# A change to a kernel

A Trainium2 kernel in Tile. Each change is traced through the code before it is run; then its result is given, and at the end why.

## The inputs

From the reference program:

~~~python
kernel_name = 'mk_gnn_preln_d1_gnn_r8_bad59f'
def setup_inputs(seed: int=0):
    np.random.seed(seed)
    _w = jnp.asarray
    def _rec_inputs():
        import jax
        import jax.numpy as jnp
        _gk = jax.random.key(seed)
        x = -0.0003713 + 1 * jax.random.normal(jax.random.fold_in(_gk, 1), (12500, 256), jnp.float32)
        src = jax.random.randint(jax.random.fold_in(_gk, 2), (200000,), 0, 12500, jnp.int32)
        dst = jnp.minimum((12500 * jax.random.uniform(jax.random.fold_in(_gk, 3), (200000,)) ** 2.0).astype(jnp.int32), 99999)
        _o = jnp.argsort(dst, stable=True)
        src = src[_o]
        dst = dst[_o]
        return (x, src, dst)
    x, src, dst = _rec_inputs()
    def _L0_gnn_setup():
        import jax, jax.numpy as jnp
        import numpy as np
        N, HID, HEADS = (6250, 256, 8)
        D = HID // HEADS
        E = 100000
        def _gnn_layer(x, edge_index, Wq, bq, Wk, bk, Wv, bv, Wskip, bskip, gamma, beta):
            n = x.shape[0]
            src, dst = (edge_index[0], edge_index[1])
            q = (x @ Wq + bq).reshape(n, HEADS, D)
            k = (x @ Wk + bk).reshape(n, HEADS, D)
            v = (x @ Wv + bv).reshape(n, HEADS, D)
            logits = jnp.einsum('ehd,ehd->eh', q[dst], k[src]) / jnp.sqrt(jnp.float32(D))
            seg_max = jax.ops.segment_max(logits, dst, num_segments=n)
            expv = jnp.exp(logits - seg_max[dst])
            denom = jax.ops.segment_sum(expv, dst, num_segments=n)
            attn = expv / denom[dst]
            agg = jax.ops.segment_sum(attn[:, :, None] * v[src], dst, num_segments=n)
            out = agg.reshape(n, HID) + (x @ Wskip + bskip)
            h = jax.nn.gelu(out, approximate=False)
            y = x + h
            mu = jnp.mean(y, axis=-1, keepdims=True)
            var = jnp.var(y, axis=-1, keepdims=True)
            return (y - mu) / jnp.sqrt(var + 1e-05) * gamma + beta
        key = jax.random.key(seed)
        ks = jax.random.split(key, 12)
        s = 0.02
        x = jax.random.normal(ks[0], (N, HID), dtype=jnp.float32)
        edge_index = jax.random.randint(ks[1], (2, E), 0, N, dtype=jnp.int64)
        Wq = jax.random.normal(ks[2], (HID, HID), dtype=jnp.float32) * s
        bq = jnp.zeros((HID,), dtype=jnp.float32)
        Wk = jax.random.normal(ks[3], (HID, HID), dtype=jnp.float32) * s
        bk = jnp.zeros((HID,), dtype=jnp.float32)
        Wv = jax.random.normal(ks[4], (HID, HID), dtype=jnp.float32) * s
        bv = jnp.zeros((HID,), dtype=jnp.float32)
        Wskip = jax.random.normal(ks[5], (HID, HID), dtype=jnp.float32) * s
        bskip = jnp.zeros((HID,), dtype=jnp.float32)
        gamma = jnp.ones((HID,), dtype=jnp.float32)
        beta = jnp.zeros((HID,), dtype=jnp.float32)
        return {'x': x, 'edge_index': edge_index, 'Wq': Wq, 'bq': bq, 'Wk': Wk, 'bk': bk, 'Wv': Wv, 'bv': bv, 'Wskip': Wskip, 'bskip': bskip, 'gamma': gamma, 'beta': beta}
    _L0_gnn_all = _L0_gnn_setup()
    _L0_gnn_in = {k: v for k, v in _L0_gnn_all.items() if k in ('Wq', 'bq', 'Wk', 'bk', 'Wv', 'bv', 'Wskip', 'bskip', 'gamma', 'beta')}
    del _L0_gnn_all
    return {'x': x, 'src': src, 'dst': dst, 'L0_gnn_Wq': _L0_gnn_in['Wq'], 'L0_gnn_bq': _L0_gnn_in['bq'], 'L0_gnn_Wk': _L0_gnn_in['Wk'], 'L0_gnn_bk': _L0_gnn_in['bk'], 'L0_gnn_Wv': _L0_gnn_in['Wv'], 'L0_gnn_bv': _L0_gnn_in['bv'], 'L0_gnn_Wskip': _L0_gnn_in['Wskip'], 'L0_gnn_bskip': _L0_gnn_in['bskip'], 'L0_gnn_gamma': _L0_gnn_in['gamma'], 'L0_gnn_beta': _L0_gnn_in['beta']}
~~~

## The kernel

This version passes the check below. Parts that the changes do not touch are left out, as marked.

~~~python
import math
from contextlib import ExitStack
import concourse.bass as bass
import concourse.tile as tile
from concourse import mybir
from concourse._compat import with_exitstack
from concourse.bass import ds
from concourse.masks import make_identity
F32 = mybir.dt.float32
BF16 = mybir.dt.bfloat16
I32 = mybir.dt.int32
AF = mybir.ActivationFunctionType
OP = mybir.AluOpType
AX = mybir.AxisListType
SP = mybir.EngineType.SP
PSUM = bass.MemoryType.PSUM
DRAM = bass.MemoryType.DRAM
P = 128
HEADS = 8
BIG = 1.0e38
OFF = 1 << 20
EPS = 1e-5
S = 8
K = 3
CH = K * P
WN = 64
NARROW = {0: 0, 2: 32, 1: 64, 3: 96}
WNN = 32
# ... lines 29 to 35 left out
def gnn_kernel(ctx: ExitStack, tc: tile.TileContext, x, src, dst, Wq, bq, Wk, bk, Wv, bv,
               Wskip, bskip, gamma, beta, out):
    nc = tc.nc
    N, HID = x.shape
    E = src.shape[0]
    D = HID // HEADS
    KC = HID // P
    SUMS = HEADS * (D + 1)
    KV = 2 * HID
    NBLK = N // P + 1
    NP = NBLK * P
    NB = next(n for n in (7, 6, 5, 4, 3, 2, 1) if NBLK % n == 0)
    assert HID % P == 0 and NP + P <= OFF and NBLK <= P and N > P
    dram = ctx.enter_context(tc.tile_pool(name="dram", bufs=1, space=DRAM))
# ... lines 50 to 56 stand in the diff
    w_q = consts.tile([P, KC, HID], F32, name="w_q")
    one_row = consts.tile([3, P], BF16, name="one_row")
    b_q3 = consts.tile([3, 2, HID], BF16, name="b_q3")
    b_s3 = consts.tile([3, 2, HID], BF16, name="b_s3")
    nc.vector.memset(one_row, 1.0)
    gam = consts.tile([P, HID], F32, name="gam")
    b_o3 = consts.tile([3, 2, HID], BF16, name="b_o3")
    eps = consts.tile([P, 1], F32, name="eps")
    nc.vector.memset(eps, EPS)
    def weights(t, w):
# ... lines 67 to 70 left out
    def pieces(b3, b, scale):
        with tc.tile_pool(name="pcs", bufs=1) as pool:
# ... lines 73 to 94 left out
        ps = psum.tile([P, KC, P], F32, name="ps_t")
# ... lines 96 to 109 left out
    def project():
        last, turned, products = None, None, []
        def behind(ins, other):
            tc.add_manual_dep(ins.ins, other.ins.name, mybir.DependencyInfo(
# ... lines 114 to 118 left out
        with tc.tile_pool(name="proj_c", bufs=1) as cpool, \
                tc.tile_pool(name="proj", bufs=2) as pool, \
                tc.tile_pool(name="proj_ps", bufs=2, space=PSUM) as psum:
            def load(b0, n):
                xt = pool.tile([P, 6, HID], F32, name="x_in", bufs=3)[:, :n, :]
                blocks = min(n, N // P - b0)
# ... lines 125 to 137 left out
            for t, w in ((w_kv[:, :, :HID], Wk), (w_kv[:, :, HID:], Wv)):
                weights(t, w)
            x_in.append(load(starts[1], sizes[1]))
            for t, a in ((b_kv[:, :HID], bk), (b_kv[:, HID:], bv)):
                rows(t, a)
            def prepare(g):
                nonlocal last
                n = sizes[g]
                if g + 2 < len(sizes):
                    x_in.append(load(starts[g + 2], sizes[g + 2]))
                xt = x_in[g]
                st = pool.tile([P, 6, 6], F32, name="st")
                mv = pool.tile([P, 6, 2], F32, name="mv")[:, :n, :]
                for b in range(n):
                    ins = nc.vector.bn_stats(st[:, b, :], xt[:, b, :])
                    if 0 < g < 4:
# ... lines 154 to 160 stand in the diff
                    behind(ins, turned)
                nc.vector.reciprocal(nr[:, :, 1], sd)
                last = nc.vector.scalar_tensor_tensor(nr[:, :, 0], mv[:, :, 0], -1.0, nr[:, :, 1],
                                                      op0=OP.mult, op1=OP.mult)
                h = pool.tile([P, 6, HID], F32, name="h", bufs=3)[:, :n, :]
# ... lines 166 to 172 stand in the diff
                    ready[g + 1] = prepare(g + 1)
                if g == 4:
                    make_near(tc, near, near_n, lambda ins: behind(ins, last))
                if g == 3:
                    for ins in [rows(gam, gamma)] + \
                            [weights(t, w) for t, w in ((w_q, Wq), (w_s, Wskip))]:
                        behind(ins, products[-1])
                    qscale = 1.0 / math.sqrt(D)
                    nc.vector.tensor_scalar(w_q, w_q, qscale, None, op0=OP.mult)
                    pieces(b_q3, bq, qscale)
                    pieces(b_s3, bskip, 1.0)
                    pieces(b_o3, beta, 1.0)
# ... lines 185 to 191 stand in the diff
                    ps_kv = psum.tile([P, 2 * HID], F32, name="ps_kv", bufs=4)
                    for c in range(KC):
                        ins = nc.tensor.matmul(ps_kv, hT[:, c, :], w_kv[:, c, :], start=c == 0,
# ... lines 195 to 201 stand in the diff
                    ready[g + 1] = prepare(g + 1)
        return products
    def queries(q_tab):
        with tc.tile_pool(name="qry", bufs=2) as pool, \
                tc.tile_pool(name="qry_ps", bufs=2, space=PSUM) as psum:
            for b in range(NBLK):
                h = pool.tile([P, HID], F32, name="h_q")
                nc.sync.dma_start(h, h_tab[b * P:(b + 1) * P, :])
                hT, _ = transposed(pool, psum, h)
                ps = psum.tile([P, HID], F32, name="ps_q")
                nc.tensor.matmul(ps, one_row, b_q3[:, 0, :], start=True, stop=False)
                for c in range(KC):
                    nc.tensor.matmul(ps, hT[:, c, :], w_q[:, c, :], start=False,
                                     stop=c == KC - 1)
# ... lines 216 to 232 stand in the diff
            for c in range(KC):
                nc.tensor.matmul(ps, hT[:, c, :], w_s[:, c, :], start=c == 0, stop=c == KC - 1)
            nc.vector.tensor_tensor(o[:, b, :], ps, o[:, b, :], op=OP.add)
        nc.scalar.activation(o, o, AF.Gelu)
        nc.vector.tensor_add(o, o, h)
        mean = pool.tile([P, n], F32, name="mean2")
        rstd = pool.tile([P, n], F32, name="rstd2")
        norm_stats(pool, o, mean, rstd)
        nm = pool.tile([P, n], F32, name="nm2")
        nc.vector.scalar_tensor_tensor(nm, mean, -1.0, rstd, op0=OP.mult, op1=OP.mult)
        for b in range(n):
            nc.scalar.activation(o[:, b, :], o[:, b, :], AF.Identity, scale=rstd[:, b:b + 1],
                                 bias=nm[:, b:b + 1])
        nc.vector.tensor_mul(o, o, gam[:, None, :].to_broadcast([P, n, HID]))
        nc.gpsimd.tensor_add(xt, xt, bet[:, None, :].to_broadcast([P, n, HID]))
        nc.vector.tensor_add(o, o, xt)
    LEN = -(-E // S)
    NST = -(-(LEN + LEN // 128) // (CH - 1))
# ... lines 251 to 255 left out
    NSLOT = (NBLK + S - 1) // 2 * 2
    assert NSLOT <= P
    pl = ctx.enter_context(tc.tile_pool(name="plan", bufs=1))
# ... lines 259 to 261 left out
    slot_row = pl.tile([1, NSLOT // 2, 4], I32, name="slot_row")
    near = pl.tile([6 * S, S * WN], BF16, name="near")
    near_n = pl.tile([6 * S, 4 * WNN + 4 * WN], BF16, name="near_n")
    e_tab = dram.tile([NST, 6 * S, CH], BF16, name="e_tab")
    pen_tab = dram.tile([NST, 2, S, CH + 1], F32, name="pen_tab")
    with tc.tile_pool(name="pln", bufs=1) as pool, tc.tile_pool(name="pln_e", bufs=1) as ep, \
            tc.tile_pool(name="pln_ps", bufs=1, space=PSUM) as psum:
        products = project()
        make_plan(tc, pool, ep, psum, src, dst, N, LEN, NST, SLACK, NT, dram, ident, flag,
                  idx, d0_row, slot_row, e_tab, pen_tab, products)
    fits = nc.values_load(flag[0:1, 0:1], min_val=0, max_val=1)
# ... lines 273 to 279 stand in the diff
        q_tab = dram.tile([NP, HID], F32, name="q_tab")
        queries(q_tab)
        walk_partitions(tc, src, dst, N, NP, HID, ident, flag, q_tab, kv_tab, gtab, dram)
        with tc.tile_pool(name="gfin", bufs=2) as pool, \
                tc.tile_pool(name="gfin_c", bufs=1) as cpool, \
                tc.tile_pool(name="gfin_ps", bufs=2, space=PSUM) as psum:
            b_s = cpool.tile([P, HID], F32, name="b_s")
            bet = cpool.tile([P, HID], F32, name="bet")
            for t, a in ((b_s, bskip), (bet, beta)):
                rows(t, a)
# ... lines 290 to 296 stand in the diff
                    nc.vector.memset(xt[:, blocks, :], 0.0)
                if blocks:
                    nc.sync.dma_start(xt[:, :blocks, :], x[b0 * P:(b0 + blocks) * P, :]
# ... lines 300 to 310 stand in the diff
                if blocks < NB and N % P:
                    nc.sync.dma_start(out[(b0 + blocks) * P:, :], o[:N % P, blocks, :])
def heads(a):
    return a.rearrange("p (h d) -> p h d", h=HEADS)
def mirrored(a, first, n):
    return bass.AP(tensor=a.tensor, offset=a.offset + first + n - 1, ap=[a.ap[0], [-1, n]])
def load_edges(nc, pool, a, E, C, fill, name):
    t = pool.tile([P, C], I32, name=name)
    full, rest = divmod(E, C)
    nc.vector.memset(t, fill)
    nc.gpsimd.dma_start(t[:full], a[:full * C].rearrange("(p c) -> p c", c=C))
    if rest:
        nc.gpsimd.dma_start(t[full:full + 1, :rest], a[full * C:].rearrange("(p c) -> p c", p=1))
# ... lines 324 to 331 left out
def make_plan(tc, pool, ep, psum, src, dst, N, LEN, NST, SLACK, NT, dram, ident, flag, idx, d0_row,
              slot_row, e_tab, pen_tab, products):
    nc = tc.nc
    E = src.shape[0]
    STEP = CH - 1
    C = -(-max(E, (S - 1) * LEN + SLACK + STEP * NST + 1) // P)
# ... lines 338 to 364 left out
    last = pool.tile([NST, S], F32, name="last")
# ... lines 366 to 376 left out
    step = pool.tile([NST, 1], F32, name="step")
    nc.gpsimd.iota(step, pattern=[[0, 1]], base=0, channel_multiplier=STEP,
                   allow_small_or_imprecise_dtypes=True)
    at = pool.tile([NST, S], F32, name="at_f")
# ... lines 381 to 388 left out
    for t, tab in ((dch, dst_p), (sch, src_p)):
# ... lines 390 to 396 left out
        ps = psum.tile([P, K, NST], F32, name="ps_i")
# ... lines 398 to 412 left out
    turn = pool.tile([NST, S], F32, name="turn")
# ... lines 414 to 436 left out
    F = NST * S
# ... lines 438 to 452 left out
    nc.vector.tensor_scalar(full, done, float(P), None, op0=OP.is_ge)
# ... lines 454 to 461 left out
    one = pool.tile([1, F], F32, name="one", tag="ge_t")
# ... lines 463 to 478 left out
    nc.gpsimd.iota(num, pattern=[[1, F]], base=0, channel_multiplier=0,
                   allow_small_or_imprecise_dtypes=True)
# ... lines 481 to 504 left out
    ps = psum.tile([1, 3, P], F32, name="ps_w")
# ... lines 506 to 512 left out
    nc.gpsimd.iota(due, pattern=[[1, M // 2], [0, 2]], base=0, channel_multiplier=0)
# ... lines 514 to 521 left out
    nc.gpsimd.iota(slot, pattern=[[1, CH]], base=0, channel_multiplier=0,
                   allow_small_or_imprecise_dtypes=True)
# ... lines 524 to 567 left out
    ps = psum.tile([2, P], F32, name="ps_w")
# ... lines 569 to 581 left out
def make_near(tc, near, near_n, late):
    nc = tc.nc
    wide = S * WN
    with tc.tile_pool(name="near", bufs=1) as pool:
        def iota(t, pattern, base=0):
            nc.gpsimd.iota(t, pattern=pattern, base=base, channel_multiplier=0,
                           allow_small_or_imprecise_dtypes=True)
        pi = pool.tile([6 * S, 2], I32, name="near_p")
        nc.gpsimd.iota(pi, pattern=[[0, 2]], base=0, channel_multiplier=1)
# ... lines 591 to 598 left out
        for out, cols in ((near, wide), (near_n, near_n.shape[1])):
            shape = [6 * S, cols]
            n = pool.tile(shape, F32, name="near_m")
            grp = pool.tile(shape, F32, name="near_g")
            if cols == wide:
                iota(n, [[0, S], [1, WN]])
                iota(grp, [[1, S], [0, WN]])
                for s, at in NARROW.items():
                    lo = s * WN + at % WN
                    rest = s * WN + (at + WNN) % WN
                    iota(n[:, lo:lo + WNN], [[1, WNN]])
                    nc.vector.memset(n[:, rest:rest + WNN], NOWHERE)
# ... lines 611 to 618 stand in the diff
            sq = pool.tile(shape, F32, name="near_s")
            nc.vector.tensor_mul(sq, n, n)
            nc.vector.tensor_copy(low_i, sq)
# ... lines 622 to 624 left out
            nc.vector.tensor_scalar(n, n, -2.0, None, op0=OP.mult)
            acc = n
            nc.vector.tensor_scalar(acc, n, pick[:, 2:3], pick[:, 0:1], op0=OP.mult, op1=OP.add)
            nc.vector.tensor_scalar(acc, acc, pick[:, 1:2], None, op0=OP.add)
            for r, t in ((3, sq), (4, low)):
                nc.vector.scalar_tensor_tensor(acc, t, pick[:, r:r + 1], acc, op0=OP.mult,
                                               op1=OP.add)
            nc.vector.tensor_scalar(grp, grp, pf[:, 0:1], None, op0=OP.is_equal)
            nc.vector.tensor_mul(out, acc, grp)
            if cols < wide:
# ... lines 635 to 645 stand in the diff
    D = HID // HEADS
    SH = S * HEADS
    KC = HID // P
    NT = table.shape[1]
    NPAIR = slot_row.shape[1]
    tab = table.rearrange("s n d -> (s n) d")
    latest = {}
    def keep(ins):
        before = latest.get(ins.ins.engine)
        if before is not None:
            tc.add_manual_dep(ins.ins, before, mybir.DependencyInfo(
                mybir.DependencyClass.NoSync, mybir.DependencyReason.DATA), reason="kept order")
        latest[ins.ins.engine] = ins.ins.name
        return ins
    def loaded(a, most):
        return nc.values_load_multi_w_load_instructions(
            a, engines=[SP], min_val=0, max_val=most,
            skip_runtime_bounds_check_because=IN_RANGE)[1]
    class Pair:
        own, depth = "", 2
        def __init__(self, pool, m, ps_h, ps_o, keep):
            self.pool, self.m, self.ps_h, self.ps_o, self.keep = pool, m, ps_h, ps_o, keep
# ... lines 668 to 675 stand in the diff
            self.y = self.o
        def fetch(self):
            self.places()
            nodes = loaded(slot_row[0:1, self.m, 0:2], N - P)
            rows = loaded(slot_row[0:1, self.m, 2:4], S * NT - P)
# ... lines 681 to 691 stand in the diff
                                              op0=OP.max))
            self.keep(nc.vector.reciprocal(self.den, self.den))
        def turn(self):
            ps = self.ps_h()
            for b in range(2):
                for c in range(KC):
                    self.keep(nc.tensor.transpose(ps[:, b, c, :], self.h[:, b, c * P:(c + 1) * P],
                                                  ident))
            self.hT = self.pool.tile([P, 2, KC, P], F32, name="hT", bufs=1)
            self.keep(nc.scalar.copy(self.hT, ps))
        def divide(self):
            self.keep(nc.vector.tensor_mul(
                self.o.rearrange("p b (h d) -> p b h d", h=HEADS),
                self.sums[:, :, HEADS:].rearrange("p b (h d) -> p b h d", h=HEADS),
                self.den[:, :, :, None].to_broadcast([P, 2, HEADS, D])))
        def skip(self):
            self.ps = self.ps_o()
            self.keep(nc.tensor.matmul(self.ps, one_row, b_s3, start=True, stop=False,
                                       skip_group_check=True))
            for b in range(2):
                for c in range(KC):
                    self.keep(nc.tensor.matmul(self.ps[:, b, :], self.hT[:, b, c, :], w_s[:, c, :],
                                               start=False, stop=False, skip_group_check=True))
# ... lines 715 to 731 left out
        def factors(self):
            self.nm = self.pool.tile([P, 2], F32, name="nm" + self.own, bufs=self.depth)
            self.keep(nc.vector.reciprocal(self.rstd, self.rstd))
            self.keep(nc.vector.scalar_tensor_tensor(self.nm, self.mv[:, :, 0], -1.0, self.rstd,
                                                     op0=OP.mult, op1=OP.mult))
        def normal(self):
            for b in range(2):
                self.keep(nc.scalar.activation(self.g[:, b, :], self.g[:, b, :], AF.Identity,
                                               scale=self.rstd[:, b:b + 1],
                                               bias=self.nm[:, b:b + 1]))
        def shifted(self):
            self.xb = hot_ps.tile([P, 2, HID], F32, name="ps_hot")
            self.keep(nc.tensor.matmul(self.xb, one_row, b_o3, start=True, stop=False,
                                       skip_group_check=True))
            for b in range(2):
                self.keep(nc.tensor.matmul(self.xb[:, b, :], ident, self.x[:, b, :], start=False,
                                           stop=True, skip_group_check=True))
        def scale(self):
            self.keep(nc.vector.tensor_mul(self.g, self.g,
                                           gam[:, None, :].to_broadcast([P, 2, HID])))
# ... lines 752 to 763 stand in the diff
            self.x = room[:, 2 * SUMS:2 * SUMS + 2 * HID].rearrange("p (b d) -> p b d", b=2)
            self.h = room[:, 2 * SUMS + 2 * HID:2 * SUMS + 4 * HID].rearrange(
                "p (b d) -> p b d", b=2)
            self.o = self.g = self.sums[:, :, HEADS:]
            self.y = self.x
        def fetch_rows(self):
# ... lines 770 to 776 stand in the diff
    rest = []
    with ExitStack() as es:
        def pool_of(name, bufs, **kw):
            return es.enter_context(tc.tile_pool(name=name, bufs=bufs, **kw))
        one = pool_of("wk1", 1)
        gath = pool_of("gath", 5)
# ... lines 783 to 786 left out
        fin = pool_of("fin", 2)
        qe_ps = pool_of("qe_ps", 2, space=PSUM)
        hot_ps = pool_of("hot_ps", 2, space=PSUM)
        xt_ps = pool_of("xt_ps", 1, space=PSUM)
        ag_ps = pool_of("ag_ps", 1, space=PSUM)
# ... lines 792 to 800 left out
        def nodes(c):
# ... lines 802 to 808 left out
        step = [dict() for _ in range(NST + 3)]
        def where(s):
            return (0, NARROW[s], WNN) if s in NARROW else (s // 2 - 1, s % 2 * WN, WN)
# ... lines 812 to 819 left out
        def windows(c):
            hw = step[c]["hw"] = hold.tile([P, 3, HID], F32, name="hw")
            for s, node in enumerate(nodes(c)):
                i, at, w = where(s)
# ... lines 824 to 827 left out
            ps = hot_ps.tile([P, 2, KC, P], F32, name="ps_hot")[:, :len(tiles)]
# ... lines 829 to 840 left out
            ps = hot_ps.tile([P, 2, HID], F32, name="ps_hot")[:, :n]
# ... lines 842 to 849 left out
            t = gath.tile([P, S, KV], F32, name="kv")
# ... lines 851 to 858 left out
            ps = hot_ps.tile([P, S * WN], F32, name="ps_hot")
# ... lines 860 to 867 left out
            ps = hot_ps.tile([P, S * WN], F32, name="ps_hot")[:, :n]
# ... lines 869 to 874 left out
            ps = qe_ps.tile([P, 2, 2, HID], F32, name="ps_qe")
# ... lines 876 to 898 left out
        def turn(c, j):
            g = step[c]
            if j == 0:
                g["xt"] = xt_ps.tile([P, 512], F32, name="ps_x")
            keep(nc.tensor.transpose(g["xt"][:SH, j * P:(j + 1) * P], g["L"][:, j, :], ident))
            if j == 0:
                keep(nc.scalar.copy(g["xt"][:SH, 0:1],
                                    low0 if c == 0 else step[c - 1]["M"][:, CH - 1:]))
# ... lines 907 to 923 left out
        def weights(c):
# ... lines 925 to 940 left out
        def add_up(c, i, tiles=range(K)):
            g = step[c]
            streams = [s for s in range(S) if where(s)[0] == i]
            if tiles[0] == 0:
                g["ps", i] = (hot_ps.tile([P, 2 * HID], F32, name="ps_hot")
                              if i == 1 or i == 2 and c == NST - 1 else
                              ag_ps.tile([P, 2 * HID], F32, name="ps_a"))[:, :SUMS]
            ps = g["ps", i]
            for j in tiles:
                for s in streams:
                    _, at, w = where(s)
                    keep(nc.tensor.matmul(ps[at:at + w, :],
                                          g["to_n"][:, j, i * P + at:i * P + at + w],
                                          g["vw"][j][:, s, :], start=j == 0,
                                          stop=j == tiles_of(c) - 1, skip_group_check=True))
            if tiles[-1] < tiles_of(c) - 1:
                return
            if i == 0:
# ... lines 959 to 980 stand in the diff
        assert all(len(ms) == 1 for c, ms in due.items() if c < NST)
        rest = due.get(NST - 1, []) + due.get(NST, [])
        prefetch(0)
# ... lines 984 to 989 left out
        nc.vector.memset(step[0]["kv"][0][0:1, :, HID - HEADS:], 0.0)
        for i in range(S // 2):
            hot_e(0, i)
        for c in range(2):
# ... lines 994 to 996 left out
            if c == 0:
                windows(2)
                for half in range(2):
                    spread(0, 0, half)
        for i in range(S // 2):
            hot_e(1, i)
        for j in range(K - 1):
            for half in range(2):
                times(0, j, half)
# ... lines 1006 to 1011 stand in the diff
            if c in due:
                pair_next = Pair(fin, due[c][0],
                                 lambda: hot_ps.tile([P, 2, KC, P], F32, name="ps_hot"),
# ... lines 1015 to 1021 stand in the diff
                gather(c + 1, j)
# ... lines 1023 to 1030 stand in the diff
                hot_n(c, half)
            total(c, K - 1)
            hot_n(c, 2)
            if before:
                before.shifted()
            turn(c, K - 1)
            if before:
                before.scale()
                before.store()
            if pair:
                pair.turn()
                pair.divisors()
                pair.skip()
            if c + 2 < NST:
                turn_windows(c + 2, 0)
            maxima(c)
            if pair:
                table_of(AF.Gelu)
                pair.divide()
            turn_back(c)
            weights(c)
# ... lines 1052 to 1057 stand in the diff
                queries(c + 2, 0)
            if pair:
                pair.gelu()
            if c + 2 < NST:
# ... lines 1062 to 1085 left out
            for half in range(2):
                times(c + 1, 1, half)
                if tiles_of(c + 1) == K:
                    spread(c + 1, K - 1, half)
            total(c + 1, 1)
            if tiles_of(c + 1) < K:
                turn(c + 1, 1)
            add_up(c, 2)
            if tiles_of(c + 1) == K:
                turn(c + 1, 1)
            before, pair = pair, pair_next
# ... lines 1097 to 1143 stand in the diff
            pair.skip()
        maxima(c)
        if pair:
            table_of(AF.Gelu)
            pair.divide()
        turn_back(c)
        weights(c)
        weigh(c, 0)
        if pair:
            pair.add()
            pair.gelu()
# ... lines 1155 to 1162 stand in the diff
            add_up(c, i, range(tiles_of(c) - 1))
        weigh(c, tiles_of(c) - 1)
        for i in range(3):
            add_up(c, i, range(tiles_of(c) - 1, tiles_of(c)))
        for p in lasts:
            p.fetch_sums()
        if pair:
            pair.stats()
            pair.root()
            pair.factors()
            pair.normal()
# ... lines 1174 to 1190 stand in the diff
            p.gelu()
        table_of(AF.Sqrt)
        for i in range(len(lasts) + 2):
            if i < len(lasts):
                lasts[i].stats()
                lasts[i].root()
            if 0 < i <= len(lasts):
                lasts[i - 1].factors()
                lasts[i - 1].normal()
                lasts[i - 1].shifted()
            if i > 1:
                lasts[i - 2].scale()
                lasts[i - 2].store()
def walk_partitions(tc, src, dst, N, NP, HID, ident, flag, q_tab, kv_tab, table, dram):
    nc = tc.nc
    E = src.shape[0]
    KV = kv_tab.shape[1]
    D = HID // HEADS
    SUMS = HID + HEADS
    ROW = SUMS + HEADS
    T = 8
    C = -(-E // (P * T)) * T
    NCHUNK = C // T
    NBLK = NP // P
    LASTROW = NP + P - 1
    SC = HEADS * (T + 1)
    sorted_d = dram.tile([P * C, 2], I32, name="sorted_d")
    walk = ExitStack()
    edge = walk.enter_context(tc.tile_pool(name="edge", bufs=1))
    dst_i = load_edges(nc, edge, dst, E, C, N, "dst_g")
    src_i = load_edges(nc, edge, src, E, C, 0, "src_g")
    with tc.tile_pool(name="zero", bufs=1) as pool:
# ... lines 1223 to 1235 left out
    same = edge.tile([P, C], F32, name="same")
    slot = edge.tile([P, C], I32, name="slot")
    label = edge.tile([P, 2], F32, name="label")
    with tc.tile_pool(name="prep", bufs=1) as pool:
# ... lines 1240 to 1246 left out
        nc.gpsimd.iota(own, pattern=[[0, 1]], base=NP, channel_multiplier=1,
                       allow_small_or_imprecise_dtypes=True)
        nc.vector.tensor_sub(own, own, label[:, 0:1])
        first = pool.tile([P, C], F32, name="prep_f")
        nc.vector.tensor_scalar(first, d, label[:, 0:1], None, op0=OP.is_equal)
        nc.vector.scalar_tensor_tensor(d, first, own, d, op0=OP.mult, op1=OP.add)
# ... lines 1253 to 1259 left out
    gath = walk.enter_context(tc.tile_pool(name="gath", bufs=3))
    acc = walk.enter_context(tc.tile_pool(name="acc", bufs=4))
    small = walk.enter_context(tc.tile_pool(name="small", bufs=3))
    loaded = {}
# ... lines 1264 to 1272 left out
        loaded[c] = (qt, kvt)
# ... lines 1274 to 1294 left out
        R = small.tile([P, HEADS, T + 1], F32, name="R")
# ... lines 1296 to 1330 left out
    with tc.tile_pool(name="mrg", bufs=1) as pool, \
            tc.tile_pool(name="mrg_ps", bufs=1, space=PSUM) as psum:
        firsts = pool.tile([P, ROW], F32, name="firsts")
        ld = nc.sync.dma_start(firsts, table[NP:, :])
        for s in scatters[-6 * T:]:
            tc.add_manual_dep(ld.ins, s.ins.name,
# ... lines 1337 to 1341 left out
        ps = psum.tile([P, 2, P], F32, name="ps_lab")
# ... lines 1343 to 1371 left out
        step = pool.tile([P, P], F32, name="step")
        nc.gpsimd.iota(step, pattern=[[-1, P]], base=0, channel_multiplier=1,
                       allow_small_or_imprecise_dtypes=True)
        nc.vector.tensor_scalar(tri[:, 0], step, 0.0, None, op0=OP.is_gt)
        nc.vector.tensor_scalar(tri[:, 1], step, 0.0, None, op0=OP.is_ge)
        prior = pool.tile([P, 2], F32, name="prior")
        before = pool.tile([P, 2, P], F32, name="before")
# ... lines 1379 to 1382 left out
        where = pool.tile([P, 2], F32, name="where")
        nc.vector.scalar_tensor_tensor(where, prior, float(OFF), label, op0=OP.mult, op1=OP.add)
# ... lines 1385 to 1398 left out
def sort_edges(tc, src_i, dst_i, sorted_d, ident, nblk):
    nc = tc.nc
    C = dst_i.shape[1]
    with tc.tile_pool(name="srt", bufs=1) as one, tc.tile_pool(name="srt2", bufs=2) as two, \
            tc.tile_pool(name="srt_ps", bufs=1, space=PSUM) as psum:
        lane = one.tile([P, P], F32, name="lane")
        nc.gpsimd.iota(lane, pattern=[[1, P]], base=0, channel_multiplier=0,
                       allow_small_or_imprecise_dtypes=True)
        step = one.tile([P, P], F32, name="s_step")
        nc.gpsimd.iota(step, pattern=[[1, P]], base=0, channel_multiplier=-1,
                       allow_small_or_imprecise_dtypes=True)
        above = one.tile([P, P], F32, name="above")
        below = one.tile([P, P], F32, name="below")
        nc.vector.tensor_scalar(above, step, 0.0, None, op0=OP.is_gt)
        nc.vector.tensor_scalar(below, step, 0.0, None, op0=OP.is_lt)
# ... lines 1414 to 1440 left out
        ps_a = psum.tile([P, nblk], F32, name="ps_a")
        ps_b = psum.tile([P, nblk], F32, name="ps_b")
        nc.tensor.matmul(ps_a, above, base, start=True, stop=True)
# ... lines 1444 to 1468 left out
            at = two.tile([P, 1], I32, name="at")
            nc.vector.tensor_add(at, pos[:, 0:1], pos[:, 1:2])
            nc.vector.tensor_add(base, base, ps)
            pair = two.tile([P, 2], I32, name="pair")
# ... lines 1473 to 1483 left out
def kernel(**inputs):
# ... lines 1485 to 1491 left out
    for name in _INS:
        a = _np.ascontiguousarray(inputs[name])
        arrays[f"in_{name}_dram"] = a
        args.append(nc.dram_tensor(f"in_{name}_dram", a.shape, _mybir.dt.from_np(a.dtype),
                                   kind="ExternalInput").ap())
    args.append(nc.dram_tensor("out_0_dram", inputs['x'].shape, _mybir.dt.float32,
# ... lines 1498 to 1502 left out
~~~

## The check

Each version is built for the chip and then run in the instruction-level simulator with its race detector on. The run must end, and the outputs must be finite and agree with the reference within bounds. A version can fail by a data race, a semaphore race, a deadlock, NaN or inf, wrong values, a read of memory that it has not written, or a refusal by the build. The simulator fills memory that was never written with NaN and refuses most reads of bytes that still belong to an earlier tile. Tile gives a tile its slot at its first write; tiles of one tag take their slots in the order in which the code first writes them, while other ready work may be reordered; a deadlock over slots is found when the kernel is built.

## Change 1, to the kernel above

~~~diff
--- before.py
+++ after.py
@@ -50,7 +50,6 @@
     consts = ctx.enter_context(tc.tile_pool(name="consts", bufs=1))
     h_tab = dram.tile([NP + WN, HID], F32, name="h_tab")
     kv_tab = dram.tile([NP, KV], F32, name="kv_tab")
-    st_tab = dram.tile([NP, 2], F32, name="st_tab")
     ident = consts.tile([P, P], F32, name="ident")
     make_identity(nc, ident)
     w_s = consts.tile([P, KC, HID], F32, name="w_s")
@@ -154,7 +153,7 @@
                         behind(ins, last)
                 for b in range(n):
                     nc.vector.bn_aggr(mv[:, b, :], st[:, b, :])
-                nr = pool.tile([P, 6, 2], F32, name="nr", bufs=3)[:, :n, :]
+                nr = pool.tile([P, 6, 2], F32, name="nr")[:, :n, :]
                 sd = pool.tile([P, 6], F32, name="sd")[:, :n]
                 ins = nc.scalar.activation(sd, mv[:, :, 1], AF.Sqrt, bias=eps)
                 if 0 < g < 3:
@@ -166,7 +165,7 @@
                 for b in range(n):
                     nc.scalar.activation(h[:, b, :], xt[:, b, :], AF.Relu, scale=nr[:, b, 1:2],
                                          bias=nr[:, b, 0:1])
-                return h, nr
+                return h
             ready = {0: prepare(0)}
             for g, (b0, n) in enumerate(zip(starts, sizes)):
                 if g > 1 and g + 1 < len(sizes):
@@ -185,7 +184,7 @@
                     zero = cpool.tile([WN, HID], F32, name="zero")
                     nc.vector.memset(zero, 0.0)
                     behind(nc.scalar.dma_start(h_tab[NP:, :], zero), products[-1])
-                h, nr = ready.pop(g)
+                h = ready.pop(g)
                 kvo = pool.tile([P, 6, KV], F32, name="kvo")[:, :n, :]
                 for b in range(n):
                     hT, turned = transposed(pool, psum, h[:, b, :])
@@ -195,7 +194,7 @@
                                                stop=c == KC - 1)
                     products.append(ins)
                     nc.vector.tensor_tensor(kvo[:, b, :], ps_kv, b_kv, op=OP.add)
-                for tab, t in ((h_tab, h), (kv_tab, kvo), (st_tab, nr)):
+                for tab, t in ((h_tab, h), (kv_tab, kvo)):
                     nc.sync.dma_start(tab[b0 * P:(b0 + n) * P, :]
                                       .rearrange("(p b) d -> p b d", p=P), t)
                 if g < 2:
@@ -216,17 +215,13 @@
                 q = pool.tile([P, HID], F32, name="q")
                 nc.scalar.copy(q, ps)
                 nc.sync.dma_start(q_tab[b * P:(b + 1) * P, :], q)
-    def finish(pool, psum, n, xt, sums, weights, mr, b_s, bet, o):
+    def finish(pool, psum, n, xt, sums, weights, h, b_s, bet, o):
         den = pool.tile([P, n, HEADS], F32, name="den")
         nc.vector.tensor_scalar(den, weights, 1e-30, None, op0=OP.max)
         nc.vector.reciprocal(den, den)
         nc.vector.tensor_mul(o.rearrange("p b (h d) -> p b h d", h=HEADS), sums,
                              den[:, :, :, None].to_broadcast([P, n, HEADS, D]))
         nc.gpsimd.tensor_add(o, o, b_s[:, None, :].to_broadcast([P, n, HID]))
-        h = pool.tile([P, n, HID], F32, name="h")
-        for b in range(n):
-            nc.scalar.activation(h[:, b, :], xt[:, b, :], AF.Relu, scale=mr[:, b, 1:2],
-                                 bias=mr[:, b, 0:1])
         for b in range(n):
             hT, _ = transposed(pool, psum, h[:, b, :])
             ps = psum.tile([P, HID], F32, name="ps_s")
@@ -273,7 +268,7 @@
     with tc.If(fits > 0) as branch:
         table = dram.tile([S, NT, SUMS], F32, name="table")
         walk_streams(tc, N, HID, NST, KL, ident, idx, d0_row, slot_row, near, near_n, e_tab, pen_tab,
-                     h_tab, kv_tab, st_tab, table, x, out, w_q, w_s, one_row, b_q3, b_s3, b_o3,
+                     h_tab, kv_tab, table, x, out, w_q, w_s, one_row, b_q3, b_s3, b_o3,
                      gam, eps)
     with branch.Else():
         gtab = dram.tile([NP + P, SUMS + HEADS], F32, name="gtab")
@@ -290,7 +285,7 @@
             for b0 in range(0, NBLK, NB):
                 xt = pool.tile([P, NB, HID], F32, name="x_f")
                 sums = pool.tile([P, NB, SUMS], F32, name="sums")
-                mr = pool.tile([P, NB, 2], F32, name="mr_f")
+                h = pool.tile([P, NB, HID], F32, name="h")
                 o = pool.tile([P, NB, HID], F32, name="o")
                 blocks = min(NB, N // P - b0)
                 if blocks < NB:
@@ -300,11 +295,11 @@
                                       .rearrange("(b p) d -> p b d", p=P))
                 if blocks < NB and N % P:
                     nc.sync.dma_start(xt[:N % P, blocks, :], x[(b0 + blocks) * P:, :])
-                for t, tab, w in ((sums, gtab, SUMS), (mr, st_tab, 2)):
+                for t, tab, w in ((sums, gtab, SUMS), (h, h_tab, HID)):
                     nc.sync.dma_start(t, tab[b0 * P:(b0 + NB) * P, :w]
                                       .rearrange("(b p) d -> p b d", p=P))
                 s4 = sums.rearrange("p b (h d) -> p b h d", h=HEADS)
-                finish(pool, psum, NB, xt, s4[:, :, :, :D], s4[:, :, :, D], mr, b_s, bet, o)
+                finish(pool, psum, NB, xt, s4[:, :, :, :D], s4[:, :, :, D], h, b_s, bet, o)
                 if blocks:
                     nc.sync.dma_start(out[b0 * P:(b0 + blocks) * P, :]
                                       .rearrange("(b p) d -> p b d", p=P), o[:, :blocks, :])
@@ -611,8 +606,8 @@
             else:
                 for s, at in NARROW.items():
                     iota(grp[:, at:at + WNN], [[0, WNN]], s)
-                iota(n[:, :P], [[0, 4], [1, WNN]])
-                iota(n[:, P:], [[0, 4], [1, WN]])
+                iota(n[:, :P], [[0, 4], [1, WNN]], -1)
+                iota(n[:, P:], [[0, 4], [1, WN]], -1)
                 iota(grp[:, P:], [[1, 4], [0, WN]], 4)
             low = pool.tile(shape, F32, name="near_l")
             low_i = pool.tile(shape, I32, name="near_i")
@@ -635,11 +630,11 @@
                 ends = pool.tile([6 * S, 1], F32, name="near_e")
                 nc.vector.tensor_sub(ends, pick[:, 3:4], pick[:, 5:6])
                 for a, w in ((0, WNN), (P, WN)):
-                    last = slice(a + w - 1, a + 4 * w, w)
-                    nc.vector.tensor_scalar(out[:, last], grp[:, last], ends, None, op0=OP.mult)
+                    first = slice(a, a + 4 * w, w)
+                    nc.vector.tensor_scalar(out[:, first], grp[:, first], ends, None,
+                                            op0=OP.mult)
 def walk_streams(tc, N, HID, NST, KL, ident, idx, d0_row, slot_row, near, near_n, e_tab, pen_tab, h_tab,
-                 kv_tab, st_tab, table, x, out, w_q, w_s, one_row, b_q3, b_s3, b_o3, gam,
-                 eps):
+                 kv_tab, table, x, out, w_q, w_s, one_row, b_q3, b_s3, b_o3, gam, eps):
     nc = tc.nc
     KV = kv_tab.shape[1]
     SUMS = HID + HEADS
@@ -668,8 +663,7 @@
         def places(self):
             self.sums = self.pool.tile([P, 2, SUMS], F32, name="sums")
             self.x = self.pool.tile([P, 2, HID], F32, name="x_f")
-            self.mr = self.pool.tile([P, 2, 2], F32, name="mr_f")
-            self.h = self.pool.tile([P, 2, HID], F32, name="h", bufs=1)
+            self.h = self.pool.tile([P, 2, HID], F32, name="h")
             self.o = self.pool.tile([P, 2, HID], F32, name="o")
             self.g = self.sums.rearrange("p b d -> p (b d)")[:, :2 * HID].rearrange(
                 "p (b d) -> p b d", b=2)
@@ -681,11 +675,7 @@
             for b, (node, row) in enumerate(zip(nodes, rows)):
                 self.keep(nc.sync.dma_start(self.sums[:, b, :], tab[ds(row, P), :]))
                 self.keep(nc.sync.dma_start(self.x[:, b, :], x[ds(node, P), :]))
-                self.keep(nc.sync.dma_start(self.mr[:, b, :], st_tab[ds(node, P), :]))
-        def norm(self):
-            for b in range(2):
-                self.keep(nc.scalar.activation(self.h[:, b, :], self.x[:, b, :], AF.Relu,
-                                               scale=self.mr[:, b, 1:2], bias=self.mr[:, b, 0:1]))
+                self.keep(nc.sync.dma_start(self.h[:, b, :], h_tab[ds(node, P), :]))
         def divisors(self):
             self.den = self.pool.tile([P, 2, HEADS], F32, name="den")
             self.keep(nc.vector.tensor_scalar(self.den, self.sums[:, :, :HEADS], 1e-30, None,
@@ -752,12 +742,14 @@
             self.keep(nc.vector.tensor_add(self.y, self.g, self.xb))
         def store(self):
             for b, node in enumerate(loaded(slot_row[0:1, self.m, 0:2], N - P)):
-                self.keep(nc.sync.dma_start(out[ds(node, P), :], self.y[:, b, :]))
+                ins = self.keep(nc.sync.dma_start(out[ds(node, P), :], self.y[:, b, :]))
+                tc.declare_no_dep(ins.ins, group="out", reason="what blocks share is the same")
+                tc.add_to_no_dep_group("out", ins.ins)
     class Last(Pair):
         own, depth = "_l", 4
-        def __init__(self, pool, m, room, small, ps_h, ps_o, keep):
+        def __init__(self, pool, m, room, ps_h, ps_o, keep):
             Pair.__init__(self, pool, m, ps_h, ps_o, keep)
-            self.room, self.mr = room, small
+            self.room = room
         def places(self):
             room = self.room
             self.sums = room[:, :2 * SUMS].rearrange("p (b d) -> p b d", b=2)
@@ -770,7 +762,7 @@
             self.places()
             for b, node in enumerate(loaded(slot_row[0:1, self.m, 0:2], N - P)):
                 self.keep(nc.sync.dma_start(self.x[:, b, :], x[ds(node, P), :]))
-                self.keep(nc.sync.dma_start(self.mr[:, b, :], st_tab[ds(node, P), :]))
+                self.keep(nc.sync.dma_start(self.h[:, b, :], h_tab[ds(node, P), :]))
         def fetch_sums(self):
             for b, row in enumerate(loaded(slot_row[0:1, self.m, 2:4], S * NT - P)):
                 self.keep(nc.sync.dma_start(self.sums[:, b, :], tab[ds(row, P), :]))
@@ -959,22 +951,15 @@
                 g["sums"] = work.tile([P, 3, SUMS], F32, name="sums_w", bufs=1)
                 g["nodes"] = nodes(c)
             keep(nc.scalar.copy(g["sums"][:, i, :], ps))
-            if c + 1 < NST and i != 1:
-                carry(c, i)
+            if c + 1 < NST:
+                for s in streams:
+                    at = where(s)[1]
+                    keep(nc.scalar.copy(step[c + 1]["kv"][0][0:1, s, HID - HEADS:],
+                                        ps[at:at + 1, :]))
             for s in streams:
                 _, at, w = where(s)
                 keep(nc.sync.dma_start(table[s, ds(g["nodes"][s], w - 1), :],
-                                       g["sums"][at:at + w - 1, i, :]))
-        def carry(c, i):
-            sums, kv = step[c]["sums"], step[c + 1]["kv"][0][0:1, :, HID - HEADS:]
-            if i == 0:
-                for s, at in NARROW.items():
-                    r = at + WNN - 1
-                    keep(nc.sync.dma_start(kv[:, s:s + 1, :], sums[r:r + 1, 0:1, :]))
-            else:
-                for b in range(2):
-                    r = b * WN + WN - 1
-                    keep(nc.sync.dma_start(kv[:, 4 + b::2, :], sums[r:r + 1, 1:3, :]))
+                                       g["sums"][at + 1:at + w, i, :]))
         due = {}
         for m in range(NPAIR):
             due.setdefault(min(NST, FIN_FIRST + m * FIN_RATE // 32), []).append(m)
@@ -1006,6 +991,29 @@
                 spread(0, j + 1, half)
             total(0, j)
             turn(0, j)
+        assert len(rest) <= 6
+        lasts, banks = [], {}
+        def room(i):
+            if i % 2 == 0:
+                room.tile = gath.tile([P, S, KV], F32, name="kv").rearrange("p s d -> p (s d)")
+            half = S * KV // 2
+            return room.tile[:, i % 2 * half:i % 2 * half + half]
+        def bank(i):
+            def get():
+                if i > 3:
+                    return (xt_ps.tile([P, 512], F32, name="ps_x") if i == 4 else
+                            ag_ps.tile([P, 2 * HID], F32, name="ps_a")).rearrange(
+                                "p (b d) -> p b d", b=2)
+                if i % 2 == 0:
+                    banks[i // 2] = qe_ps.tile([P, 2, 2, HID], F32, name="ps_qe")
+                return banks[i // 2][:, i % 2]
+            return get
+        def last(i):
+            if i < len(rest):
+                lasts.append(Last(fin, rest[i], room(i),
+                                  lambda: hot_ps.tile([P, 2, KC, P], F32, name="ps_hot"),
+                                  bank(i), keep))
+                lasts[i].fetch_rows()
         pair = before = None
         for c in range(NST - 1):
             pair_next = None
@@ -1015,7 +1023,6 @@
                                  lambda: ag_ps.tile([P, 2 * HID], F32, name="ps_a").rearrange(
                                      "p (b d) -> p b d", b=2),
                                  keep)
-                pair_next.fetch()
             if c + 3 < NST:
                 windows(c + 3)
             for j in range(min(K - 1, tiles_of(c + 1))):
@@ -1023,8 +1030,6 @@
             if before:
                 before.factors()
                 before.normal()
-            if pair:
-                pair.norm()
             for half in range(2):
                 times(c, K - 1, half)
                 spread(c + 1, 0, half)
@@ -1052,6 +1057,11 @@
             weigh(c, 0)
             if tiles_of(c + 1) == K:
                 gather(c + 1, K - 1)
+            if pair_next:
+                pair_next.fetch()
+            if c == NST - 2:
+                for i in range(6):
+                    last(i)
             if pair:
                 pair.add()
             if c + 2 < NST:
@@ -1097,47 +1107,22 @@
             if c > 1:
                 step[c - 2] = None
         c = NST - 1
-        assert len(rest) <= 6
-        mrs = one.tile([P, 6, 2, 2], F32, name="mr_l")
-        lasts, banks = [], {}
-        def room(i):
-            if i % 2 == 0:
-                room.tile = gath.tile([P, S, KV], F32, name="kv").rearrange("p s d -> p (s d)")
-            half = S * KV // 2
-            return room.tile[:, i % 2 * half:i % 2 * half + half]
-        def bank(i):
-            def get():
-                if i % 2 == 0:
-                    banks[i // 2] = qe_ps.tile([P, 2, 2, HID], F32, name="ps_qe")
-                return banks[i // 2][:, i % 2]
-            return get
-        def last(i):
-            if i < len(rest):
-                lasts.append(Last(fin, rest[i], room(i), mrs[:, i],
-                                  lambda: hot_ps.tile([P, 2, KC, P], F32, name="ps_hot"),
-                                  bank(i), keep))
-                lasts[i].fetch_rows()
-        for i in range(6):
-            last(i)
         if before:
             before.factors()
             before.normal()
-        if pair:
-            pair.norm()
         for j in range(tiles_of(c)):
             if tiles_of(c) == K and j < 2:
                 times(c, K - 1, j)
             hot_n(c, j)
             if tiles_of(c) == K and j == 1:
                 total(c, K - 1)
+        if before:
+            before.shifted()
         if tiles_of(c) == K:
             turn(c, K - 1)
         if before:
-            before.shifted()
             before.scale()
             before.store()
-        for p in lasts[:2]:
-            p.norm()
         if pair:
             pair.turn()
             pair.divisors()
@@ -1155,8 +1140,6 @@
         for p in lasts[:2]:
             p.turn()
             p.skip()
-        for p in lasts[2:4]:
-            p.norm()
         for j in range(1, tiles_of(c) - 1):
             weigh(c, j)
         for i in range(3):
@@ -1174,17 +1157,12 @@
             pair.shifted()
             pair.scale()
             table_of(AF.Gelu)
-        for p in lasts[2:4]:
+        for p in lasts[2:]:
             p.turn()
             p.skip()
-        for p in lasts[4:]:
-            p.norm()
         if pair:
             pair.store()
-        for i, p in enumerate(lasts):
-            if i > 3:
-                p.turn()
-                p.skip()
+        for p in lasts:
             p.divisors()
             p.divide()
             p.add()
~~~

### Trace

1. Hunks in order.
- `st_tab` is removed, with its store in `project` and its parameter.
- `nr` goes from `bufs=3` to the pool's 2; `prepare` returns only `h`.
- `finish` takes `h`; the Else branch loads it from `h_tab` into tag "h" of `gfin`.
- `make_near`: the `near_n` iotas start at -1; the special column moves from last to first.
- `Pair.places`: `mr_f` is removed, "h" gets 2 slots; `fetch` loads `h` from `h_tab`; `norm` is removed.
- `store`: the `out` DMAs join a no-dependency group "out".
- `Last` loses `mr` and loads `h` into its room.
- `add_up`: the `carry` DMAs become `nc.scalar.copy` from PSUM `ps[at:at + 1, :]`; the table store reads `at + 1:at + w`.
- `room`, `bank`, `last` move before the loop; `bank` 4 and 5 use "ps_x" and "ps_a".
- `pair_next.fetch()` moves behind `gather(c + 1, K - 1)`; all `last(i)` run there at `c == NST - 2`.
- Tail: `before.shifted()` precedes `turn`; `lasts[2:]` turn and skip together.

2. Constants. N = 12500, NBLK = 98, NP = 12544, NB = 7, SUMS = 264, KV = 512, LEN = 25000. NST = ceil(25195 / 383) = 66, so the moved block runs at c = 64. NSLOT = 105 // 2 * 2 = 104, NPAIR = 52.

3. `nr`. Are 2 slots enough? The last remaining readers are the Relu activations inside the same `prepare`. The slot of group g is released without anything from group g + 1.

4. `h_tab` in place of `norm`. The store uses the same `tab[b0 * P:(b0 + n) * P, :]` pattern that served `st_tab`, with `h` computed by the same Relu, scale and bias. `queries` already reads it by node row. Pair reads end at row N - P + 127 = 12499; the Else reads end at 14 × 896 = 12544 = NP. Both lie in rows `project` writes. The row order of `load` is in lines left out.

5. Window shift. Before, column j of a window stood for offset j and the last column was the carried row. Now column j stands for j - 1, column 0 is special, and the store takes `at + 1:at + w`, w - 1 rows, matching `ds(g["nodes"][s], w - 1)`. `first = slice(a, a + 4 * w, w)` gives 0, 32, 64, 96 and 128, 192, 256, 320: the `i * P + at` of each stream. `sq` of -1 is 1, and column 0 is overwritten through `ends`. The shift is consistent.

6. Carry copy. Sources start at PSUM partitions 0, 32, 64, 96 for i = 0 and 0, 64 for i = 1, 2; the destination is partition 0, 264 fp32 columns (248 to 511). ScalarE may read PSUM. Whether it may move a start partition from 96 to 0 the Trainium skill does not say; the starts are quadrant boundaries. Its neighbour on ScalarE is the `g["sums"]` copy from the same bank, one engine, so no collision. The destination tile was written by `gather(c + 1, 0)` at the top of the trip.

7. `declare_no_dep` on `out`. Slot nodes are clamped to N - P, so blocks can overlap; the declared reason covers equal values. The pair is exempted by declaration, and this is the main race candidate.

8. `pair_next.fetch()` later. Tags "sums", "x_f", "h", "o" have 2 slots. At the fetch, `before.store()` is already issued and `pair` holds one slot of each. The fetch waits only for earlier instructions, so no cycle arises.

9. "kv" slots at c = 64. `gath` has 5 slots, and rooms take one tile per two entries of `rest`. Each step has `tiles_of` tiles. Does a free slot exist for each room?
- Step 64's three tiles: `times(c, K - 1, half)` at the top of trip 64 reads tile 2; `weigh(c, 0)` precedes the block; `weigh(c, 1)`, `weigh(c, 2)` follow it, by the tail's order, in left-out lines 1062 to 1085.
- Steady state confirms that `weigh` holds the tile: `gather(c + 1, K - 1)` is placed directly after `weigh(c, 0)`. At the top of a trip 3 tiles of step c plus 2 of step c + 1 make exactly 5; the sixth is gathered only once tile (c, 0) is done. If `vw[j]` aliases the kv tile, it is held further, to `add_up(c, 2)`; the placing directly after `weigh(c, 0)` makes `weigh` the likely releasing reader.
- At the block, tiles (64, 1) and (64, 2) are live, plus step 65's `tiles_of(65)` tiles. With 2 tiles, 4 are live and room 0 fits. With 3, none fits.

10. Do the waiting rooms close a cycle? Room 1's first write is a SP DMA under `keep`, waiting for the release of (64, 1), that is for `weigh(64, 1)`, later in code on compute engines. Later kept SP instructions queue behind it. `weigh(64, 1)` and `weigh(64, 2)` need `weights(64)` and kv tiles already gathered; neither needs a later SP DMA unless kept compute order puts one in front. Between lie `pair.add`, `pair.gelu`, `queries(c + 2)` (skipped, 66 < 66 is false); their data was fetched in trip 63. With `tiles_of(65)` = 2: rooms take the slots of (64, 0), (64, 1), (64, 2), and 2 + 3 = 5. No cycle.

11. With `tiles_of(65)` = 3 and len(rest) of 5 or 6, room 2 needs the slot of (65, 0), freed by `weigh(65, 0)` in the tail. SP then stalls ahead of the table stores of `add_up(64, i)` and `before.store()`. `weigh(65, 0)` follows `add_up(64, 2)` in kept order; "sums_w" of step 64 needs only step 63's stores, issued earlier, and the carry is now a ScalarE copy rather than an SP DMA. Edges needed: LEN plus SLACK minus 65 × 383 = 24895 leaves 105 plus slack, near 300 or below; `KL`, `tiles_of`, FIN_FIRST and FIN_RATE are left out. Lines 1062 to 1085 are left out too, so no cycle is shown.

12. PSUM. `bank(4)` takes "ps_x" at skip, after `turn_back` and `weights(65)`; `bank(5)` takes "ps_a" after `add_up(65, 0)` is copied out and `pair.gelu()` has read its bank. "ps_qe" has 2 slots for banks 0 and 1. Each [P, 2, 256] fp32 view is one 2 KiB bank, opened by `start=True`. `before.shifted()` allocates "ps_hot", and `turn` uses "ps_x", so `store` still releases it.

13. Space. `fin` gains 2 KiB for "h" and drops `mr_f`; `gfin` keeps one "h" tag. The total cannot be formed.

14. Weighing. No certain fault appears in the printed lines. Possible ones: a "kv" slot deadlock, then the cross-partition ScalarE copy, then the `out` exemption. The riskiest access is the room write at c = 64, closed by the count 2 + 3 = 5 under `gath = pool_of("gath", 5)`. A pass is forecast.

Verdict before the run: it passes the check (chance of passing: 62 in 100).

### Result

The version failed with a data race.

~~~text
RaceCondition: Single-core race (core 0)
WRITE(out_0_dram) without proper synchronization with prior op WRITE(out_0_dram) that updates DMAHW6_49 to 3344, but this WRITE only waited on DMAHW6_49 >= 3328. Both are SDMA packets (numbered per (queue, engine) ring, over the whole run, in the order their producers registered them): prior is packets on HWDGE queue of SP (qSPDynamicHW) engines 0,1,2,3,4,5,6,7,8,9,10,11,12,13,14,15 (#1663 on engine 0); current is packets on HWDGE queue of SP (qSPDynamicHW) engines 0,1,2,3,4,5,6,7,8,9,10,11,12,13,14,15 (#1664 on engine 0): same ring (engine 0), but no packet from #1663 up to (not including) #1 [cut]
Prior Instruction I-24315 :  SP DMACopy wait:S[DMAHW6_49]>=3328 out=[dt.float32@out_0_dram_set:R[SP_tmp_60598][[256, 128], [1, 256]], R64[SP_bcreg1_lo:SP_bcreg1_hi]] in=[dt.float32@kv_23741_set+2832:[[4096, 128], [1, 256]], R64[SP_bcreg1_lo:SP_bcreg1_hi]] queue=qSPDynamicHW mode=Copy oob_is_err=True cce_op=AluOpType.bypass single_packet=False ant_dge_precooked=True  update:S[DMAHW6_49]+=16
Current Instruction I-24332 :  SP DMACopy wait:S[DVE_49]>=3987 out=[dt.float32@out_0_dram_set:R[SP_tmp_60602][[256, 128], [1, 256]], R64[SP_bcreg1_lo:SP_bcreg1_hi]] in=[dt.float32@kv_23760_set+528:[[4096, 128], [1, 256]], R64[SP_bcreg1_lo:SP_bcreg1_hi]] queue=qSPDynamicHW mode=Copy oob_is_err=True cce_op=AluOpType.bypass single_packet=False ant_dge_precooked=True  update:S[DMAHW7_49]+=16
~~~

## Trying a fix

Step 7 of the trace named this race. I-24315 and I-24332 are both `out` stores, from the rooms `kv_23741_set` and `kv_23760_set`; the current one waits only on DVE_49 >= 3987, since group "out" drops its wait for DMAHW6_49 to reach 3344. The repair removes both group calls from `store`.

~~~diff
--- before.py
+++ after.py
@@ -743,7 +743,5 @@
         def store(self):
             for b, node in enumerate(loaded(slot_row[0:1, self.m, 0:2], N - P)):
-                ins = self.keep(nc.sync.dma_start(out[ds(node, P), :], self.y[:, b, :]))
-                tc.declare_no_dep(ins.ins, group="out", reason="what blocks share is the same")
-                tc.add_to_no_dep_group("out", ins.ins)
+                self.keep(nc.sync.dma_start(out[ds(node, P), :], self.y[:, b, :]))
     class Last(Pair):
         own, depth = "_l", 4
~~~

Without the group, each `out` store at a register offset waits for the completion of the earlier `out` store, as in the passing kernel, so overlapping blocks are ordered. The restored waits reach only earlier SP stores, whose data never depends on a later one, so they close no cycle. The build had already passed slot allocation. What remains is a fault behind the race: wrong values from the shifted window or the ScalarE carry copy. Chance of passing: 85 in 100.

The patched version passed the check.

The pass confirms the cause and shows that the rest of change 1, the later fetches, "kv" rooms, shifted windows and ScalarE carry copy included, meets the check in this version; no hunk was tested alone, and the patched version was not run on a chip. The patch cures the fault: `store` again gets real waits. It gives up only the exemption, and with it any overlap between `out` stores. The printed lines show no second place with such a declaration.

## Why change 1 failed

Overlap is certain: NPAIR = 52 pairs store 104 blocks of 128 rows, 13312 rows in all, into 12500.

By the Trainium skill, "DMA: Bandwidth & Descriptors", a later descriptor on one ring may finish writing before an earlier one; the completion semaphore orders them. Tile's dependency tracking supplied that wait before the change. `keep` adds only a `NoSync` issue order.

On a chip the two writes would be unordered. That is harmless only if shared rows carry equal values, which depends on how `slot_row` is built, in lines left out (not run).

The trace in hindsight. Step 7 stood on the fault and even called it "the main race candidate", but left it untested at "The pair is exempted by declaration". The forecast of a pass then needed the declaration to bind the race detector too. A `tc` declaration feeds Tile's scheduling and removes a wait, while the detector still sees two writes. The step never listed which waits were lost.

The printed code showed the risk: the tail loop issues the stores of consecutive `lasts` on SP with no other kept SP DMA printed between them, each gated by its own `scale`, and 104 × 128 exceeds 12500.

"Slot nodes are clamped to N - P" has no support in the printed lines: `loaded(..., N - P)` passes the limit as `max_val` and skips the runtime bounds check. Any clamp would stand in lines left out.

Step 14 ranked the exemption last and named the room write as riskiest. It closed that on "2 + 3 = 5", which assumes an unprinted `tiles_of(65)`. The patched version keeps the room writes and passes, so they bring no deadlock there. Step 12 is wrong that `store` releases "ps_hot": the `out` DMA reads `self.y`, and the last reader of `self.xb` is the `tensor_add` in `scale`. The counts in steps 2 and 6 hold.

To carry over. When a change declares away the dependency between DMAs that write one DRAM tensor at register offsets, ask whether any two of them may share rows. More rows written than rows present proves that some do; fewer does not rule it out. Then look for a remaining completion wait, direct or through other work, between every two that may share rows. Equal values and a shared queue do not order the writes.
